# A change to a kernel

A Trainium2 kernel in Tile for eight cores. Each change is traced through the code before it is run; then its result is given, and at the end why.

## The inputs

From the reference program:

~~~python
kernel_name = 'mk_seq_preln_d1_jaxref_r4_cc7249'
~~~

The reference program's inputs, by name, type and shape, before any split over the cores:

~~~text
L0_attn_x: bfloat16 [16, 512, 256]
L0_attn_Wq: bfloat16 [256, 256]
L0_attn_bq: bfloat16 [256]
L0_attn_Wk: bfloat16 [256, 256]
L0_attn_bk: bfloat16 [256]
L0_attn_Wv: bfloat16 [256, 256]
L0_attn_bv: bfloat16 [256]
L0_attn_Wo: bfloat16 [256, 256]
L0_ffn_router_w: bfloat16 [8, 256]
L0_ffn_router_b: bfloat16 [8]
L0_ffn_temperature: bfloat16 [1]
L0_ffn_wg: bfloat16 [8, 256, 512]
L0_ffn_wp: bfloat16 [8, 256, 512]
L0_ffn_wo: bfloat16 [8, 512, 256]
~~~

## The kernel

This version passes the check below. Parts that the changes do not touch are left out, as marked.

~~~python
from concourse import bass, mybir
from concourse.masks import make_identity
from concourse.libnrt import PhysicalAddress, get_dma_mask_from_physical, logical_to_physical_core_id
FP = mybir.dt.float32
BF = mybir.dt.bfloat16
U32 = mybir.dt.uint32
A = mybir.ActivationFunctionType
O = mybir.AluOpType
X = mybir.AxisListType.X
CAP = 168
ROWS = 192
def input_shard_spec():
    return {"L0_attn_x": (("core_a", "core_b", "hbm"), None, None)}
def kernel(tc, ins, outs):
    nc = tc.nc
    v, s, g_, pe = nc.vector, nc.scalar, nc.gpsimd, nc.tensor
    x = ins["L0_attn_x"]
    out = outs[0]
    ALL = [list(range(8))]
    with tc.sbuf_pool(name="const", bufs=1) as cp, tc.sbuf_pool(name="work", bufs=2) as wp_, \
            tc.psum_pool(name="pm", bufs=2) as pm:
        ES = {mybir.EngineType.PE, mybir.EngineType.Activation, mybir.EngineType.DVE}
# ... lines 23 to 26 left out
        xs = cp.tile([128, 8, 256], BF, name="xs")
        wn = {}
        for nm in ("k", "q"):
            wn[nm] = cp.tile([128, 2, 256], BF, name="wn" + nm)
        def ldx(eng, c0, n):
            b = c0 // 4
            eng.dma_start(out=xs[:, c0:c0 + n, :], in_=x[b].rearrange("(c p) e -> p c e", p=128)[:, c0 - 4 * b:c0 - 4 * b + n, :])
        def ldw(eng, t, nm):
            eng.dma_start(out=t[:], in_=ins[nm][:, :].rearrange("(c p) e -> p c e", p=128))
# ... lines 36 to 39 left out
        wv_n = cp.tile([128, 2, 256], BF, name="wvn")
        bqk = cp.tile([4, 2, 4, 32], BF, name="bqk")
        bv = cp.tile([128, 256], BF, name="bv")
        ident = cp.tile([128, 128], BF, name="ident")
        make_identity(nc, ident[:])
        halfc = cp.tile([128, 4], FP, name="halfc")
# ... lines 46 to 50 left out
        warm = cp.tile([128, 4], FP, name="warm")
# ... lines 52 to 54 left out
        wo_n = cp.tile([128, 2, 256], BF, name="won")
        nc.sync.dma_start(out=wo_n[:], in_=ins["L0_attn_Wo"][:, :].rearrange("(c p) e -> p c e", p=128))
        rb = cp.tile([128, 8], BF, name="rb")
        nc.sync.dma_start(out=rb[:], in_=ins["L0_ffn_router_b"][:].partition_broadcast(128))
        tmp = cp.tile([128, 1], BF, name="tmp")
        nc.sync.dma_start(out=tmp[:], in_=ins["L0_ffn_temperature"][:].partition_broadcast(128))
        rw_n = cp.tile([8, 256], BF, name="rwn")
        nc.sync.dma_start(out=rw_n[:], in_=ins["L0_ffn_router_w"][:, :])
        xrT = []
        for b in range(2):
            t = cp.tile([128, 2, 512], BF, name=f"xrT{b}")
            nc.sync.dma_start_transpose(out=t[:], in_=x[b])
            xrT.append(t)
        wg = cp.tile([128, 8, 2, 512], BF, name="wg")
        wpp = cp.tile([128, 8, 2, 512], BF, name="wpp")
        wo = cp.tile([128, 8, 4, 256], BF, name="wo")
# ... lines 71 to 74 left out
        ohs = [[cp.tile([128, 4, 2, ROWS], BF, name=f"oh{b}{k}") for k in range(4)] for b in range(2)]
        hs = [cp.tile([128, 4, ROWS], BF, name=f"h{k}") for k in range(4)]
        ind = cp.tile([128, 4], FP, name="ind")
        sel4 = ident[:].rearrange("p (a b) -> p a b", a=4)
        augq = cp.tile([128, 512], BF, name="augq")
        augk = cp.tile([128, 512], BF, name="augk")
        v.memset(augq[:], 0.0)
        wT = {}
        for nm in ("k", "q"):
            wT[nm] = cp.tile([128, 2, 16, 32], BF, name="wT" + nm)
# ... lines 85 to 93 left out
        bqkf = {nm: cp.tile([128, 4], FP, name=f"bf{nm}") for nm in ("q", "k")}
        identf = cp.tile([128, 128], FP, name="identf")
        ones = cp.tile([128, 128], FP, name="ones")
        onesb = cp.tile([128, 128], BF, name="onesb")
        io8i = cp.tile([128, 8], mybir.dt.int32, name="io8i")
        io8 = cp.tile([128, 8], FP, name="io8")
        base8 = cp.tile([128, 8], FP, name="base8")
        triu = cp.tile([128, 128], BF, name="triu")
        ioci = cp.tile([128, CAP], mybir.dt.int32, name="ioci")
        ioc = cp.tile([128, CAP], BF, name="ioc")
# ... lines 104 to 121 left out
        invT = cp.tile([128, 1], FP, name="invT")
        sumrw = cp.tile([128, 8], FP, name="sumrw")
        rwT = cp.tile([128, 2, 8], BF, name="rwT")
        woT = cp.tile([128, 2, 272], BF, name="woT")
        wvT = cp.tile([128, 2, 256], BF, name="wvT")
        def mm(shape, dt=FP, nm="mm"):
            return pm.tile(list(shape), dt, name=nm, tag="mm")
        def prep_qk(nm, eng):
            pt = mm([128, 2, 256], BF)
            for c in range(2):
                for f in range(2):
                    pe.transpose(pt[:, c, 128 * f:128 * f + 128], wn[nm][:, f, 128 * c:128 * c + 128], ident[:])
            src = pt[:].rearrange("p c (h d) -> p c h d", h=16)
            (s.copy if eng is s else v.tensor_copy)(wT[nm][:, :, :, 0:16], src)
        def prep_v():
            pt = mm([128, 2, 256], BF)
            for c in range(2):
                for f in range(2):
                    pe.transpose(pt[:, c, 128 * f:128 * f + 128], wv_n[:, f, 128 * c:128 * c + 128], ident[:])
            v.tensor_copy(wvT[:], pt[:])
        def prep_o():
            pt = mm([128, 2, 256], BF)
            for c in range(2):
                for f in range(2):
                    pe.transpose(pt[:, c, 128 * f:128 * f + 128], wo_n[:, f, 128 * c:128 * c + 128], ident[:])
            v.tensor_copy(woT[:, :, 0:256], pt[:])
            ptr = mm([128, 2, 8], BF)
            for c in range(2):
                pe.transpose(ptr[:, c, :], rw_n[:, 128 * c:128 * c + 128], ident[0:8, 0:8])
            v.tensor_copy(rwT[:], ptr[:])
        def prep_r():
# ... lines 153 to 158 left out
            mh = wp_.tile([128, 2, 8], FP, name="mh")
# ... lines 160 to 165 left out
        def lnstats(src):
            st = wp_.tile([128, 4, 6], FP, name="st1")
            mv = wp_.tile([128, 4, 2], FP, name="mv1")
            rs = wp_.tile([128, 4], FP, name="rs1")
            for c in range(4):
                v.bn_stats(st[:, c, :], src[:, c, :])
                v.bn_aggr(mv[:, c, :], st[:, c, :])
            g_.tensor_scalar(rs[:], mv[:, :, 1], 1e-5, None, O.add)
            g_.tensor_tensor(rs[:], rs[:], halfc[:], O.pow)
            return mv, rs
        def lnapply(src, dst, mv, rs, eng):
            for c in range(4):
                eng.tensor_scalar(dst[:, c, :], src[:, c, :], mv[:, c, 0:1], rs[:, c:c + 1], O.subtract, O.mult)
        def tr_tok(src, dst, copy):
            pt = mm([128, 2, 512], BF)
            for e in range(2):
                for c in range(4):
                    pe.transpose(pt[:, e, 128 * c:128 * c + 128], src[:, c, 128 * e:128 * e + 128], ident[:])
            copy(dst[:], pt[:])
# ... lines 185 to 187 left out
        for b in range(2):
            qT.append(ap_.tile([128, 4, 512], BF, name=f"qt{b}"))
            kT.append(ap_.tile([128, 4, 512], BF, name=f"kt{b}"))
            va = ap_.tile([128, 4, 16, 32], BF, name=f"va{b}")
            vA.append(va)
            xT1.append(ap_.tile([128, 2, 512], BF, name=f"xT{b}"))
        def ln1(b, eng):
            xn = ap_.tile([128, 4, 256], BF, name="xn", bufs=1)
            src = xs[:, 4 * b:4 * b + 4]
            lnapply(src, xn, *lnstats(src), eng)
            return xn
        def qk(b, gi, nm, cuts=(0, 512), dst=None, xT=None):
            dst = (qT[b] if nm == "q" else kT[b])[:, gi, :] if dst is None else dst[:]
            xT = xT or xT1[b]
            ps = mm([128, 512])
            for c in range(2):
                pe.matmul(ps[:], wT[nm][:, c, 4 * gi:4 * gi + 4, :].rearrange("p a b -> p (a b)"), xT[:, c, :], start=c == 0, stop=c == 1)
            for lo, hi in zip(cuts, cuts[1:]):
                v.scalar_tensor_tensor(dst[:, lo:hi], ps[:, lo:hi], bqkf[nm][:, gi:gi + 1], aug[nm][:, lo:hi], O.add, O.add)
        def vproj(b, t2, dst=None, xT=None):
            dst, xT = dst or vA[b], xT or xT1[b]
            ps = mm([128, 2, 256])
            for t in range(2):
                for c in range(2):
                    pe.matmul(ps[:, t, :], xT[:, c, 128 * (2 * t2 + t):128 * (2 * t2 + t) + 128], wvT[:, c, :], start=c == 0, stop=c == 1)
            v.tensor_tensor(dst[:, 2 * t2:2 * t2 + 2, :, 0:16], ps[:].rearrange("p t (h d) -> p t h d", h=16),
                            bv[:].rearrange("p (h d) -> p h d", h=16).unsqueeze(1).to_broadcast([128, 2, 16, 16]), O.add)
        mine = [cp.tile([128, 1024], BF, name=f"mine{b}") for b in range(2)]
        rcp = cp.tile([128, 2, 4, 2, 8], FP, name="rcp")
        attk = [cp.tile([128, 4, 256], BF, name=f"attk{b}") for b in range(2)]
        def scores(u, pr):
            b, gi, kc = u
            ps = psc.tile([128, 2, 512], FP, name="ps", tag="ps")
            for j in range(2):
                r = 32 * (2 * pr + j)
                pe.matmul(ps[:, j, :], kT[b][r:r + 32, gi, 128 * kc:128 * kc + 128], qT[b][r:r + 32, gi, :],
                          start=True, stop=True, tile_position=(r, 0))
            return ps
        def expo(ps):
            p = ap_.tile([128, 2, 512], BF, name="p", bufs=15)
            s.activation(p[:], ps[:], A.Exp, scale=0.25)
            return p
        po = [None]
# ... lines 231 to 245 left out
        def wt(nm, shape=(128, 4, 8), dt=FP):
            return wp_.tile(list(shape), dt, name=nm)
        def b4(a):
            return a.unsqueeze(2).to_broadcast([128, 4, 8])
        def b8(a):
            return a.unsqueeze(1).to_broadcast([128, 4, 8])
        res = [None, None]
        state = [{}, {}]
        fl = cp.tile([128, 4], FP, name="fl")
        def after(b, tail):
            ev = v.tensor_copy
            def ev2(dst, src):
                s.copy(dst[:, 0], src[:, 0])
                v.tensor_copy(dst[:, 1], src[:, 1])
            st = state[b]
            def keep(key, make):
                if key not in st:
                    st[key] = make()
                return st[key]
            def s_att():
                st["aT"] = wp_.tile([128, 2, 512], BF, name="aT", bufs=1)
                tr_tok(attk[b], st["aT"], ev2 if tail else ev)
                keep("x1", lambda: wp_.tile([128, 4, 256], FP, name="x1"))
                keep("L", lambda: wt("L"))
                keep("st", lambda: wt("st", (128, 4, 6)))
                keep("mv", lambda: wt("mv", (128, 4, 2)))
                keep("rs", lambda: wt("rs", (128, 4)))
                keep("xn", lambda: wp_.tile([128, 4, 256], BF, name="xn2"))
            def s_wo(ts):
                def go():
                    for t in ts:
# ... lines 277 to 279 left out
                        for c in range(2):
                            pe.matmul(ps[:, 256:264], xrT[b][:, c, 128 * t:128 * t + 128], rwT[:, c, :], start=False, stop=c == 1 and not tail)
                        if tail:
                            pe.matmul(ps[:, 0:256], ident[:], xs[:, 4 * b + t, :], start=False, stop=True)
                            s.copy(st["x1"][:, t, :], ps[:, 0:256])
                        else:
                            v.tensor_tensor(st["x1"][:, t, :], ps[:, 0:256], xs[:, 4 * b + t, :], O.add)
                        v.tensor_reduce(st["L"][:, t, :], ps[:, 256:272].rearrange("p (a e) -> p e a", a=2), X, O.add)
                        if tail:
                            v.bn_stats(st["st"][:, t, :], ps[:, 0:256])
                            v.bn_aggr(st["mv"][:, t, :], st["st"][:, t, :])
                    for t in () if tail else ts:
                        v.bn_stats(st["st"][:, t, :], st["x1"][:, t, :])
                        v.bn_aggr(st["mv"][:, t, :], st["st"][:, t, :])
                return go
            def s_ln():
                mv, rs, L = st["mv"], st["rs"], st["L"]
                g_.tensor_scalar(rs[:], mv[:, :, 1], 1e-5, None, O.add)
                g_.tensor_tensor(rs[:], rs[:], halfc[:], O.pow)
                t1 = wt("t1")
                v.tensor_tensor(t1[:], b4(mv[:, :, 0]), b8(sumrw[:]), O.mult)
                v.tensor_tensor(L[:], L[:], t1[:], O.subtract)
                v.tensor_tensor(L[:], L[:], b4(rs[:]), O.mult)
                v.tensor_tensor(L[:], L[:], b8(rb[:]), O.add)
                rm = wt("rm", (128, 4))
                v.tensor_reduce(rm[:], L[:], X, O.max)
                v.tensor_tensor(L[:], L[:], b4(rm[:]), O.subtract)
                lnapply(st["x1"], st["xn"], mv, rs, g_)
                g_.tensor_tensor(st["x1"][:], st["x1"][:], st["xn"][:], O.add)
            def s_c1():
                pt = mm([8, 4, 128])
                for t in range(4):
                    pe.transpose(pt[:, t, :], st["L"][:, t, :], identf[:])
                keep("cm", lambda: wt("cm", (8, 1)))
                v.tensor_reduce(st["cm"][:], pt[:].rearrange("p a b -> p (a b)"), X, O.max)
            def s_c2():
                pcm = mm([128, 8])
                pe.matmul(pcm[:], st["cm"][:].to_broadcast([8, 128]), identf[0:8, 0:8], start=True, stop=True)
                L = st["L"]
                v.tensor_tensor(L[:], L[:], b8(pcm[:]), O.subtract)
                keep("K", lambda: wt("K"))
            def s_c3():
                L = st["L"]
                s.activation(st["K"][:], L[:], A.Exp, scale=invT[:])
                keep("r", lambda: wt("rsk", (128, 4)))
                keep("c", lambda: wt("csk", (128, 8)))
                keep("G", lambda: wt("G"))
                keep("R", lambda: wt("R", dt=BF))
                v.tensor_reduce(st["r"][:], st["K"][:], X, O.add)
                v.reciprocal(st["r"][:], st["r"][:])
                v.tensor_tensor(st["R"][:], st["K"][:], b4(st["r"][:]), O.mult)
            def s_it(it):
                def go():
                    K, r, c, G = st["K"], st["r"], st["c"], st["G"]
                    pc = mm([128, 8])
                    for t in range(4):
                        pe.matmul(pc[:], onesb[:], st["R"][:, t, :], start=t == 0, stop=t == 3)
                    v.reciprocal(c[:], pc[:])
                    v.tensor_tensor(G[:], K[:], b8(c[:]), O.mult)
                    if it < 2:
                        v.tensor_reduce(r[:], G[:], X, O.add)
                        v.reciprocal(r[:], r[:])
                        v.tensor_tensor(st["R"][:], K[:], b4(r[:]), O.mult)
                    else:
                        s_m()
                return go
            def s_m():
                r, G = st["r"], st["G"]
                v.tensor_tensor(G[:], G[:], b4(r[:]), O.mult)
                m8 = keep("m8", lambda: wt("m8"))
                ix = wt("ix", dt=U32)
                for t in range(4):
                    v.max(m8[:, t, :], G[:, t, :])
                for t in range(4):
                    v.max_index(ix[:, t, :], m8[:, t, :], G[:, t, :])
                ixf = wt("ixf", (128, 4, 2))
                v.tensor_copy(ixf[:], ix[:, :, 0:2])
                o1 = keep("o1", lambda: wt("o1"))
                m = keep("m", lambda: wt("m", dt=BF))
                v.tensor_tensor(o1[:], b8(io8[:]), b4(ixf[:, :, 0]), O.is_equal)
                v.tensor_tensor(m[:], b8(io8[:]), b4(ixf[:, :, 1]), O.is_equal)
                v.tensor_tensor(m[:], o1[:], m[:], O.add)
                st["oh"] = ohs[b]
            def s_top():
                m = st["m"]
                pr = mm([128, 4, 8])
                pe.matmul(pr[:], triu[:], m[:], start=True, stop=False)
                for d in range(1, 4):
                    pe.matmul(pr[:, d:4, :], onesb[:], m[:, 0:4 - d, :], start=False, stop=d == 3)
                rk = keep("rk", lambda: wt("rk"))
                v.scalar_tensor_tensor(rk[:], pr[:], 1.0, m[:], O.add, O.mult)
                v.tensor_scalar(rk[:], rk[:], -1.0, None, O.add)
                v.tensor_reduce(fl[:, 1 + b:2 + b], rk[:].rearrange("p a b -> p (a b)"), X, O.max)
                if b:
                    v.tensor_scalar(fl[:, 1:3], fl[:, 1:3], float(CAP), None, O.is_ge)
            def s_gates():
                G, m, m8 = st["G"], st["m"], st["m8"]
                q = wt("q", (128, 4))
                v.tensor_reduce(q[:], G[:], X, O.add)
                v.tensor_scalar(q[:], q[:], 1e-8, 1e-8, O.add, O.mult)
                v.tensor_tensor(q[:], q[:], m8[:, :, 0], O.add)
                v.tensor_tensor(q[:], q[:], m8[:, :, 1], O.add)
                v.reciprocal(q[:], q[:])
                gk = keep("gk", lambda: wt("gk", (128, 4, 2)))
                v.tensor_tensor(gk[:], m8[:, :, 0:2], q[:].unsqueeze(2).to_broadcast([128, 4, 2]), O.mult)
                gw = keep("gw", lambda: wt("gw", dt=BF))
                v.tensor_tensor(G[:], G[:], m[:], O.mult)
                v.tensor_tensor(gw[:], G[:], b4(q[:]), O.mult)
                keep("idx", lambda: wt("idx", (128, 2, 4), U32))
                v.tensor_scalar(keep("ov", lambda: wt("ov"))[:], st["rk"][:], float(CAP), None, O.is_ge)
                res[b] = (st["xn"], st["x1"], gw, st["oh"], st["idx"], gk)
            def rows_ops():
                pos, p1, rows = wt("pos"), wt("p1"), wt("rows", (128, 2, 4))
                rk, m, ov = st["rk"], st["m"], st["ov"]
                return [
                    lambda: v.tensor_tensor(pos[:], rk[:], b8(base8[:]), O.add),
                    lambda: v.scalar_tensor_tensor(pos[:], ov[:], 4096.0, pos[:], O.mult, O.add),
                    lambda: v.tensor_scalar(pos[:], pos[:], 4.0 * ROWS if b else 8.0 * ROWS, None, O.min),
                    lambda: v.tensor_tensor(p1[:], st["o1"][:], pos[:], O.mult),
                    lambda: v.tensor_tensor(pos[:], m[:], pos[:], O.mult),
                    lambda: v.tensor_reduce(rows[:, 0, :], p1[:], X, O.add),
                    lambda: v.tensor_reduce(rows[:, 1, :], pos[:], X, O.add),
                    lambda: v.tensor_tensor(rows[:, 1, :], rows[:, 1, :], rows[:, 0, :], O.subtract),
                    lambda: v.tensor_copy(st["idx"][:], rows[:]),
                ]
            def s_rows():
                for f in rows_ops():
                    f()
            st["rows_ops"] = rows_ops
            def oh_ops(k):
                return [lambda e=e, t=t: v.tensor_scalar(st["oh"][k][:, t, e, 0:CAP], ioc[:], st["rk"][:, t, 2 * k + e:2 * k + e + 1], None, O.is_equal)
                        for e in range(2) for t in range(4)]
            st["oh_ops"] = oh_ops
            def s_oh(k, v=v):
                def go():
                    for e in range(2):
                        for t in range(4):
                            v.tensor_scalar(st["oh"][k][:, t, e, 0:CAP], ioc[:], st["rk"][:, t, 2 * k + e:2 * k + e + 1], None, O.is_equal)
                return go
            wos = [s_wo(range(4))] if tail else [s_wo((0, 1)), s_wo((2, 3))]
            return [s_att] + wos + [s_ln, s_c1] + ([lambda: (s_c2(), s_c3())] if tail else [s_c2, s_c3]) + [s_it(i) for i in range(3)] + [s_top] + ([s_oh(0), s_gates, s_oh(3, g_), s_oh(1), s_oh(2)] if tail else
                    [s_oh(0), s_gates, s_oh(1, g_), s_oh(2, g_), s_oh(3)]) + [s_rows]
        tp_ = ptl = None
        def tm(shape, dt=FP):
            return ptl.tile(list(shape), dt, name="tm", tag="tm") if phase[0] else mm(shape, dt)
        phase = [0]
        def copy(dst, src):
            (s.copy if phase[0] else v.tensor_copy)(dst, src)
        yd = [nc.dram_tensor("yd0", [8 * ROWS + 1, 256], BF), nc.dram_tensor("yd1", [4 * ROWS + 1, 256], BF)]
        zrow = cp.tile([1, 256], BF, name="zrow")
        v.memset(zrow[:], 0.0)
        for b in range(2):
            nc.sync.dma_start(out=yd[b][(8 - 4 * b) * ROWS:(8 - 4 * b) * ROWS + 1, :], in_=zrow[:])
        class Sparse:
            def __init__(self, b):
                self.b = b
                self.xg, self.H, self.PO = {}, {}, {}
                self.xn, self.acc, self.gw, self.oh, self.idx, self.gk = res[b]
                self.ohf = [o[:].rearrange("p t e s -> p t (e s)") for o in self.oh]
            def gather(self, e):
                pgt = tm([128, 2, CAP])
                for d in range(2):
                    for t in range(4):
                        pe.matmul(pgt[:, d, :], self.xn[:, t, 128 * d:128 * d + 128], self.oh[e // 2][:, t, e % 2, 0:CAP], start=t == 0, stop=t == 3)
                xg = cp.tile([128, 2, CAP], BF, name="xg", bufs=6)
                self.xg[e] = xg
                return lambda: copy(xg[:], pgt[:])
            def gates(self):
                self.gs = tp_.tile([128, 12, 2], FP, name="gs")
                self.ohT = tp_.tile([128, 6, 512], BF, name="ohT")
                gsp = mm([128, 12, 2])
                for T in range(6, 12):
                    k = T // 3
                    for t in range(4):
                        pe.matmul(gsp[:, T, :], self.ohf[k][:, t, 128 * (T % 3):128 * (T % 3) + 128], self.gw[:, t, 2 * k:2 * k + 2], start=t == 0, stop=t == 3)
                return lambda: v.tensor_copy(self.gs[:, 6:12, :], gsp[:, 6:12, :])
            def gp(self, e, f2):
                if not f2:
                    self.H[e] = hs[e % 4]
                if not phase[0]:
                    for f in (2 * f2, 2 * f2 + 1):
                        ps = mm([128, 2, CAP])
                        for k, w in enumerate((wg, wpp)):
                            for c in range(2):
                                pe.matmul(ps[:, k, :], w[:, e, c, 128 * f:128 * f + 128], self.xg[e][:, c, :], start=c == 0, stop=c == 1)
                        rg = cp.tile([128, 2, CAP], BF, name="rg", bufs=3)
                        v.tensor_scalar(rg[:, 0, :], ps[:, 0, :], 0.0, None, O.max)
                        v.tensor_tensor(self.H[e][:, f, 0:CAP], ps[:, 1, :], rg[:, 0, :], O.mult)
                    return None
                pg = tm([128, 2, CAP])
                pp = tm([128, 2, CAP])
                for w, dst in ((wg, pg), (wpp, pp)):
                    for f in range(2):
                        for c in range(2):
                            pe.matmul(dst[:, f, :], w[:, e, c, 128 * (2 * f2 + f):128 * (2 * f2 + f) + 128], self.xg[e][:, c, :], start=c == 0, stop=c == 1)
                def ev():
                    rg = cp.tile([128, 2, CAP], BF, name="rg", bufs=3)
                    s.activation(rg[:], pg[:], A.Relu)
                    v.tensor_tensor(self.H[e][:, 2 * f2:2 * f2 + 2, 0:CAP], pp[:], rg[:], O.mult)
                return ev
            def trans(self, ep, half):
                tiles = (3 * ep + 1, 3 * ep + 2) if half else (3 * ep,)
                pT = mm([128, len(tiles), 512], BF)
                for k, T in enumerate(tiles):
                    for t in range(4):
                        pe.transpose(pT[:, k, 128 * t:128 * t + 128], self.ohf[ep][:, t, 128 * (T % 3):128 * (T % 3) + 128], ident[:])
                return lambda: v.tensor_copy(self.ohT[:, tiles[0] - 6:tiles[-1] - 5, :], pT[:])
            def yy(self, ep):
                if not ep:
                    self.Y = (tp_ if self.b else cp).tile([128, 12, 256], BF, name=f"Y{self.b}")
                y0, y1, y2 = tm([128, 256]), tm([128, 256]), tm([128, 256])
                H0, H1 = self.H[2 * ep], self.H[2 * ep + 1]
                for f in range(4):
                    pe.matmul(y0[:], H0[:, f, 0:128], wo[:, 2 * ep, f, :], start=f == 0, stop=f == 3)
                for f in range(4):
                    pe.matmul(y1[0:64, :], H0[:, f, 128:192], wo[:, 2 * ep, f, :], start=f == 0, stop=f == 3, tile_position=(0, 0))
                    pe.matmul(y1[64:128, :], H1[:, f, 0:64], wo[:, 2 * ep + 1, f, :], start=f == 0, stop=f == 3, tile_position=(0, 64))
                for f in range(4):
                    pe.matmul(y2[:], H1[:, f, 64:192], wo[:, 2 * ep + 1, f, :], start=f == 0, stop=f == 3)
                def ev():
                    T, Y = 3 * ep, self.Y
                    if not self.b or ep < 2:
                        for k, y in enumerate((y0, y1, y2)):
                            s.copy(Y[:, T + k, :], y[:])
                        nc.sync.dma_start(out=yd[self.b][128 * T:128 * T + 384, :].rearrange("(k p) d -> p k d", p=128), in_=Y[:, T:T + 3, :])
                        return
                    gs = self.gs
                    s.mul(Y[:, T, :], y0[:], gs[:, T, 0:1])
                    s.mul(Y[0:64, T + 1, :], y1[0:64, :], gs[0:64, T + 1, 0:1])
                    s.mul(Y[64:128, T + 1, :], y1[64:128, :], gs[64:128, T + 1, 1:2])
                    s.mul(Y[:, T + 2, :], y2[:], gs[:, T + 2, 1:2])
                return ev
            def out(self, t):
                return mine[self.b][:, 256 * t:256 * t + 256]
            def comb(self, t, last):
                if not last:
                    self.PO[t] = tm([128, 256])
                po = self.PO[t]
                for T in range(9, 12) if last else range(6, 9):
                    pe.matmul(po[:], self.ohT[:, T - 6, 128 * t:128 * t + 128], self.Y[:, T, :], start=T == 6, stop=T == 11)
                if not last:
                    return None
                return lambda: v.tensor_tensor(self.out(t), po[:], self.acc[:, t, :], O.add)
            def fetch(self):
                self.yg = tp_.tile([128, 2, 4, 256], BF, name="yg", bufs=2)
                for t in range(4):
                    for k in range(2):
                        g_.indirect_dma_start(out=self.yg[:, k, t, :], out_offset=None, in_=yd[self.b][:, :],
                                              in_offset=bass.IndirectOffsetOnAxis(ap=self.idx[:, k, t:t + 1], axis=0))
            def mix(self, t):
                acc, gk = self.acc[:, t, :], self.gk
                v.scalar_tensor_tensor(acc, self.yg[:, 0, t, :], gk[:, t, 0:1], acc, O.mult, O.add)
                v.scalar_tensor_tensor(acc if self.b else self.out(t), self.yg[:, 1, t, :], gk[:, t, 1:2], acc, O.mult, O.add)
        drip = []
        def run(seq, n=1):
            ev = None
            for f in seq:
                nev = f()
                if ev:
                    ev()
                ev = nev
                for _ in range(min(n, len(drip))):
                    drip.pop(0)()
                yield
            if ev:
                ev()
        def pieces_a(S):
            seq = [lambda: S.gather(0), lambda: S.gather(1)]
            for ep in range(4):
                for e in (2 * ep, 2 * ep + 1):
                    seq += [lambda e=e: S.gp(e, 0), lambda e=e: S.gp(e, 1)]
                    if e + 2 < 8:
                        seq.append(lambda e=e: S.gather(e + 2))
                    if e == 2 * ep and ep:
                        seq.append(lambda ep=ep: S.yy(ep - 1))
            return run(seq + [lambda: None, lambda: S.yy(3)])
        def pieces_b(S, Sa):
            seq = [lambda: S.gather(0), lambda: S.gather(1)]
            for ep in range(4):
                for e in (2 * ep, 2 * ep + 1):
                    seq += [lambda e=e: S.gp(e, 0), lambda e=e: S.gp(e, 1)]
                    if e == 2:
                        seq.append(lambda: S.yy(0))
                    if e == 4:
                        seq.append(S.fetch)
                    if e + 2 < 8:
                        seq.append(lambda e=e: S.gather(e + 2))
                    if e in (3, 4):
                        seq += [lambda e=e: Sa.mix(2 * e - 6), lambda e=e: Sa.mix(2 * e - 5)]
                    if e == 3:
                        seq += [S.gates, lambda: S.yy(1)]
                    if ep > 1:
                        seq.append(lambda ep=ep, e=e: S.trans(ep, e % 2))
            part = lambda t, last: lambda: S.comb(t, last)
            mix = lambda t: lambda: S.mix(t)
            seq += [lambda: S.yy(2), mix(0), part(0, 0), mix(1), lambda: S.yy(3), part(1, 0), part(0, 1), part(1, 1), part(2, 0), mix(2), part(2, 1),
                    part(3, 0), mix(3), part(3, 1)]
            return run(seq, 2)
        I32 = mybir.dt.int32
        flags = cp.tile([1, 4], I32, name="flags")
        def range_ops():
            r2 = rcp[:].rearrange("p a b c d -> p (a b c d)")
            return [
                lambda: v.tensor_reduce(fl[:, 0:1], r2, X, O.max),
                lambda: v.tensor_reduce(fl[:, 3:4], r2, X, O.min),
                lambda: v.tensor_scalar(fl[:, 0:1], fl[:, 0:1], 1e30, None, O.is_gt),
                lambda: v.tensor_scalar(fl[:, 3:4], fl[:, 3:4], 1e-30, None, O.is_lt),
                lambda: v.tensor_tensor(fl[:, 0:1], fl[:, 0:1], fl[:, 3:4], O.add),
                lambda: v.memset(fl[:, 3:4], 0.0),
            ]
        def s_flags():
            ps = mm([1, 8])
            pe.matmul(ps[:, 0:4], ones[:, 0:1], fl[:], start=True, stop=True)
            v.tensor_copy(flags[:], ps[:, 0:4])
            v.tensor_tensor(flags[:, 3:4], flags[:, 0:1], flags[:, 1:2], O.max)
            v.tensor_tensor(flags[:, 3:4], flags[:, 3:4], flags[:, 2:3], O.max)
        ALLE = [mybir.EngineType.PE, mybir.EngineType.Activation, mybir.EngineType.DVE, mybir.EngineType.Pool, mybir.EngineType.SP]
        def flag(ap, engines=ALLE):
            return nc.values_load(ap, engines=engines)
        def dense(b, e, fb, xT, gov):
            h = fb.tile([128, 4, 512], BF, name="fh")
            for f in range(4):
# ... lines 602 to 605 left out
                r = fb.tile([128, 512], BF, name="fr")
                s.activation(r[:], pg[:], A.Relu)
                v.tensor_tensor(h[:, f, :], pp[:], r[:], O.mult)
            acc = res[b][1]
            for t in range(4):
                y = tm([128, 256])
                for f in range(4):
                    pe.matmul(y[:], h[:, f, 128 * t:128 * t + 128], wo[:, e, f, :], start=f == 0, stop=f == 3)
                v.scalar_tensor_tensor(acc[:, t, :], y[:], gov[:, t, e:e + 1], acc[:, t, :], O.mult, O.add)
        def mend_overflow(b, fb):
            st = state[b]
            xT = fb.tile([128, 2, 512], BF, name=f"fxT{b}")
            tr_tok(st["xn"], xT, v.tensor_copy)
            gov = fb.tile([128, 4, 8], FP, name=f"fgov{b}")
            v.tensor_tensor(gov[:], st["gw"][:], st["ov"][:], O.mult)
            cnt = fb.tile([1, 8], I32, name=f"fcnt{b}")
            ps = mm([1, 8])
            for t in range(4):
                pe.matmul(ps[:], ones[:, 0:1], st["ov"][:, t, :], start=t == 0, stop=t == 3)
            v.tensor_copy(cnt[:], ps[:])
            for e in range(8):
                with tc.If(flag(cnt[0:1, e:e + 1]) > 0):
                    dense(b, e, fb, xT, gov)
        def mend_softmax(fb):
            q1, k1 = fb.tile([128, 512], BF, name="fq"), fb.tile([128, 512], BF, name="fk")
            va, xT = fb.tile([128, 4, 16, 32], BF, name="fva"), fb.tile([128, 2, 512], BF, name="fxT")
            p, pT = fb.tile([128, 512], BF, name="fp"), fb.tile([128, 4, 128], BF, name="fpT")
            mx, rc, xn = fb.tile([128, 1], FP, name="fmx"), fb.tile([128, 1], FP, name="frc"), fb.tile([128, 4, 256], BF, name="fxn")
            v.memset(va[:, :, :, 16:32], 1.0)
            for b in range(2):
                src = xs[:, 4 * b:4 * b + 4]
                lnapply(src, xn, *lnstats(src), v)
                tr_tok(xn, xT, v.tensor_copy)
                for t2 in range(2):
                    vproj(b, t2, va, xT)
                for gi in range(4):
                    qk(b, gi, "q", dst=q1, xT=xT)
                    qk(b, gi, "k", dst=k1, xT=xT)
                    for i in range(4):
                        h, r = 4 * gi + i, 32 * i
                        for t in range(4):
                            sc = tm([128, 512])
                            pe.matmul(sc[:], q1[r:r + 32, 128 * t:128 * t + 128], k1[r:r + 32, :], start=True, stop=True, tile_position=(r, 0))
                            v.tensor_reduce(mx[:], sc[:], X, O.max)
                            v.tensor_scalar(mx[:], mx[:], -0.25, None, O.mult)
                            s.activation(p[:], sc[:], A.Exp, scale=0.25, bias=mx[:])
                            pt = mm([128, 4, 128], BF)
                            for k in range(4):
                                pe.transpose(pt[:, k, :], p[:, 128 * k:128 * k + 128], ident[:])
                            v.tensor_copy(pT[:], pt[:])
                            o = mm([128, 32])
                            for k in range(4):
                                pe.matmul(o[:], pT[:, k, :], va[:, k, h, :], start=k == 0, stop=k == 3)
                            v.reciprocal(rc[:], o[:, 16:17])
                            v.tensor_scalar(attk[b][:, t, 16 * h:16 * h + 16], o[:, 0:16], rc[:], None, O.mult)
            for b in range(2):
                for f in after(b, True):
                    f()
            for _ in pieces_a(SA[0]):
                pass
            s_flags()
        def mend():
            with tc.sbuf_pool(name="fb", bufs=1) as fb:
                with tc.If(flag(flags[0:1, 0:1]) > 0):
                    mend_softmax(fb)
                for b in range(2):
                    with tc.If(flag(flags[0:1, 1 + b:2 + b]) > 0):
                        mend_overflow(b, fb)
        def prelude():
            xn = ap_.tile([128, 4, 256], BF, name="xn", bufs=1)
            st = wp_.tile([128, 4, 6], FP, name="st0")
            mv = wp_.tile([128, 4, 2], FP, name="mv0")
            rs = wp_.tile([128, 4], FP, name="rs0")
            nb = wp_.tile([128, 4], FP, name="nb0")
# ... lines 680 to 694 left out
            for hf in range(2):
# ... lines 696 to 699 left out
                c += 1
                s.activation(xn[:, c, :], xs[:, c, :], A.Identity, bias=nb[:, c:c + 1], scale=rs[:, c:c + 1])
                for c in (2 * hf, 2 * hf + 1):
                    for e in range(2):
                        pe.transpose(pt[:, e, 128 * c:128 * c + 128], xn[:, c, 128 * e:128 * e + 128], ident[:])
                if not hf:
                    for k, nm in enumerate(("q", "k")):
                        v.tensor_copy(bqkf[nm][:], pb[:, k, :])
            v.tensor_copy(xT1[0][:, 0, :], pt[:, 0, :])
            s.copy(xT1[0][:, 1, :], pt[:, 1, :])
            prep_v()
            qk(0, 0, "q")
# ... lines 712 to 716 left out
        def at(n, f):
            bg.setdefault(n, []).append(f)
        xnb = []
        jobs = [lambda: qk(0, 1, "q"), lambda: qk(0, 1, "k"), lambda: vproj(0, 0), lambda: vproj(0, 1),
# ... lines 721 to 724 left out
        slot = [0, 1, 2, 3, 4, 5, 6, 7, 8, 9, 10, 10, 11, 12, 13, 14, 15, 18, 21, 22, 24]
        for n, f in zip(slot, jobs):
            at(n, f)
        at(1, lambda: xnb.append(ln1(1, g_)))
        SA = []
        stages = after(0, False)
        mid = {25: stages.pop(6)}
        bg.setdefault(24, []).insert(0, stages.pop(5))
        for n, f in zip((18, 19, 20, 21, 23, 25, 26, 27, 28, 28, 29, 28, 28), stages):
            at(n, f)
        pa = []
        def start_a():
            SA.append(Sparse(0))
            pa.append(pieces_a(SA[0]))
        at(29, start_a)
        for n in range(30, 32):
# ... lines 741 to 744 left out
        pts = {}
        for n, u in enumerate(units):
            ps = [expo(pend[0])]
            mid.get(n, lambda: None)()
            ps.append(expo(pend[1]))
            pts.setdefault(n // 4, []).append(ps)
            if n + 1 < len(units):
                pend = [scores(units[n + 1], 0), scores(units[n + 1], 1)]
            if n >= 4:
                m, q = n // 4 - 1, n % 4
                for q in ((2 * q, 2 * q + 1) if q < 2 else ()) if m == 3 else (q,):
                    pv(m, q, pts[m])
            for f in bg.get(n, []):
# ... lines 758 to 765 left out
        def send_all():
            with tc.collective(replica_groups=ALL, shared_outs=[e[:] for e in every], sems=8) as cc:
                for arm in tc.SwitchCoreId([mybir.EngineType.Pool, mybir.EngineType.SP], n=256):
# ... lines 769 to 774 left out
                    if me:
                        for k in range(8):
                            cc.remote_dma(every[k][:, me - 1, :], quarter(k), remote_sem=cc.sems[k],
                                          pid=to.pnc, routing_id=to.rid, dma_engine_mask=masks[me])
                    else:
                        cc.wait_entry_barrier(synchronizes=[])
                        to_out = out.rearrange("(r b) (t p) d -> b t p r d", b=2, p=128)
# ... lines 782 to 785 left out
                            nc.sync.dma_start(out=to_out[k // 4, k % 4, :, 1:], in_=every[k][:])
        ev_cm = tc.sbuf_pool(name="ev", bufs=1, reuse_waits="tile")
        ev_ = ev_cm.__enter__()
        every = [ev_.tile([128, 7, 256], BF, name=f"every{k}") for k in range(8)]
        gen = pa[0]
        next(gen)
        chain = after(1, True)
        chain.insert(10, s_flags)
        chain, rest = chain[:-4], chain[-4:]
        for i, (f, k) in enumerate(zip(chain, (2, 1, 5, 2, 2, 2, 2, 4, 2, 1, 0, 1))):
            f()
            if i == 1:
                stages[-2]()
                drip += range_ops()
                drip += state[0]["rows_ops"]()
            for _ in range(k):
                next(gen, None)
        for _ in gen:
            pass
        rest[0]()
        assert not drip
        def finish():
            nonlocal tp_
            drip.extend(state[1]["oh_ops"](1) + state[1]["oh_ops"](2) + state[1]["rows_ops"]())
            with tc.sbuf_pool(name="tail", bufs=1, reuse_waits="tile") as tp_:
                SA[0].fetch()
                for _ in pieces_b(Sparse(1), SA[0]):
                    pass
        with tc.If(flag(flags[0:1, 3:4]) > 0, preferred_fallthrough_block=False) as cmp:
            mend()
            finish()
        with cmp.Else():
            finish()
        ordered.__exit__(None, None, None)
        send_all()
        pt_cm.__exit__(None, None, None)
        ev_cm.__exit__(None, None, None)
~~~

## The check

Each version is built for the chip and then run in the instruction-level simulator with its race detector on. The run must end, and the outputs must be finite and agree with the reference within bounds. A version can fail by a data race, a semaphore race, a deadlock, NaN or inf, wrong values, a read of memory that it has not written, or a refusal by the build. The simulator fills memory that was never written with NaN and refuses most reads of bytes that still belong to an earlier tile. Tile gives a tile its slot at its first write; tiles of one tag take their slots in the order in which the code first writes them, while other ready work may be reordered; a deadlock over slots is found when the kernel is built.

## Change 1, to the kernel above

~~~diff
--- before.py
+++ after.py
@@ -372,22 +372,29 @@
                 v.tensor_reduce(fl[:, 1 + b:2 + b], rk[:].rearrange("p a b -> p (a b)"), X, O.max)
                 if b:
                     v.tensor_scalar(fl[:, 1:3], fl[:, 1:3], float(CAP), None, O.is_ge)
+            def gates_ops():
+                G, m, m8 = st["G"], st["m"], st["m8"]
+                q, gm = wt("q", (128, 4)), wt("gm")
+                gk = keep("gk", lambda: wt("gk", (128, 4, 2)))
+                gw = keep("gw", lambda: wt("gw", dt=BF))
+                keep("idx", lambda: wt("idx", (128, 2, 4), U32))
+                ov = keep("ov", lambda: wt("ov"))
+                res[b] = (st["xn"], st["x1"], gw, st["oh"], st["idx"], gk)
+                return [
+                    lambda: v.tensor_reduce(q[:], G[:], X, O.add),
+                    lambda: v.tensor_tensor(gm[:], G[:], m[:], O.mult),
+                    lambda: v.tensor_scalar(q[:], q[:], 1e-8, 1e-8, O.add, O.mult),
+                    lambda: v.tensor_scalar(ov[:], st["rk"][:], float(CAP), None, O.is_ge),
+                    lambda: v.tensor_tensor(q[:], q[:], m8[:, :, 0], O.add),
+                    lambda: v.tensor_tensor(q[:], q[:], m8[:, :, 1], O.add),
+                    lambda: v.reciprocal(q[:], q[:]),
+                    lambda: v.tensor_tensor(gk[:], m8[:, :, 0:2], q[:].unsqueeze(2).to_broadcast([128, 4, 2]), O.mult),
+                    lambda: v.tensor_tensor(gw[:], gm[:], b4(q[:]), O.mult),
+                ]
             def s_gates():
-                G, m, m8 = st["G"], st["m"], st["m8"]
-                q = wt("q", (128, 4))
-                v.tensor_reduce(q[:], G[:], X, O.add)
-                v.tensor_scalar(q[:], q[:], 1e-8, 1e-8, O.add, O.mult)
-                v.tensor_tensor(q[:], q[:], m8[:, :, 0], O.add)
-                v.tensor_tensor(q[:], q[:], m8[:, :, 1], O.add)
-                v.reciprocal(q[:], q[:])
-                gk = keep("gk", lambda: wt("gk", (128, 4, 2)))
-                v.tensor_tensor(gk[:], m8[:, :, 0:2], q[:].unsqueeze(2).to_broadcast([128, 4, 2]), O.mult)
-                gw = keep("gw", lambda: wt("gw", dt=BF))
-                v.tensor_tensor(G[:], G[:], m[:], O.mult)
-                v.tensor_tensor(gw[:], G[:], b4(q[:]), O.mult)
-                keep("idx", lambda: wt("idx", (128, 2, 4), U32))
-                v.tensor_scalar(keep("ov", lambda: wt("ov"))[:], st["rk"][:], float(CAP), None, O.is_ge)
-                res[b] = (st["xn"], st["x1"], gw, st["oh"], st["idx"], gk)
+                for f in gates_ops():
+                    f()
+            st["gates_ops"] = gates_ops
             def rows_ops():
                 pos, p1, rows = wt("pos"), wt("p1"), wt("rows", (128, 2, 4))
                 rk, m, ov = st["rk"], st["m"], st["ov"]
@@ -444,15 +451,12 @@
                 xg = cp.tile([128, 2, CAP], BF, name="xg", bufs=6)
                 self.xg[e] = xg
                 return lambda: copy(xg[:], pgt[:])
-            def gates(self):
-                self.gs = tp_.tile([128, 12, 2], FP, name="gs")
-                self.ohT = tp_.tile([128, 6, 512], BF, name="ohT")
-                gsp = mm([128, 12, 2])
-                for T in range(6, 12):
-                    k = T // 3
-                    for t in range(4):
-                        pe.matmul(gsp[:, T, :], self.ohf[k][:, t, 128 * (T % 3):128 * (T % 3) + 128], self.gw[:, t, 2 * k:2 * k + 2], start=t == 0, stop=t == 3)
-                return lambda: v.tensor_copy(self.gs[:, 6:12, :], gsp[:, 6:12, :])
+            def weigh(self):
+                self.ohg = [tp_.tile([128, 4, 2, ROWS], BF, name=f"ohg{k}") for k in (2, 3)]
+                self.ohT = tp_.tile([128, 4, 6, 128], BF, name="ohT")
+                for t in range(4):
+                    for k in (2, 3):
+                        g_.tensor_tensor(self.ohg[k - 2][:, t], self.oh[k][:, t], self.gw[:, t, 2 * k:2 * k + 2].unsqueeze(2).to_broadcast([128, 2, ROWS]), O.mult)
             def gp(self, e, f2):
                 if not f2:
                     self.H[e] = hs[e % 4]
@@ -477,13 +481,11 @@
                     s.activation(rg[:], pg[:], A.Relu)
                     v.tensor_tensor(self.H[e][:, 2 * f2:2 * f2 + 2, 0:CAP], pp[:], rg[:], O.mult)
                 return ev
-            def trans(self, ep, half):
-                tiles = (3 * ep + 1, 3 * ep + 2) if half else (3 * ep,)
-                pT = mm([128, len(tiles), 512], BF)
-                for k, T in enumerate(tiles):
-                    for t in range(4):
-                        pe.transpose(pT[:, k, 128 * t:128 * t + 128], self.ohf[ep][:, t, 128 * (T % 3):128 * (T % 3) + 128], ident[:])
-                return lambda: v.tensor_copy(self.ohT[:, tiles[0] - 6:tiles[-1] - 5, :], pT[:])
+            def trans(self, t):
+                pT = mm([128, 6, 128], BF)
+                for T in range(6):
+                    pe.transpose(pT[:, T, :], self.ohg[T // 3][:, t].rearrange("p e s -> p (e s)")[:, 128 * (T % 3):128 * (T % 3) + 128], ident[:])
+                return lambda: s.copy(self.ohT[:, t], pT[:])
             def yy(self, ep):
                 if not ep:
                     self.Y = (tp_ if self.b else cp).tile([128, 12, 256], BF, name=f"Y{self.b}")
@@ -498,16 +500,10 @@
                     pe.matmul(y2[:], H1[:, f, 64:192], wo[:, 2 * ep + 1, f, :], start=f == 0, stop=f == 3)
                 def ev():
                     T, Y = 3 * ep, self.Y
+                    for k, y in enumerate((y0, y1, y2)):
+                        s.copy(Y[:, T + k, :], y[:])
                     if not self.b or ep < 2:
-                        for k, y in enumerate((y0, y1, y2)):
-                            s.copy(Y[:, T + k, :], y[:])
                         nc.sync.dma_start(out=yd[self.b][128 * T:128 * T + 384, :].rearrange("(k p) d -> p k d", p=128), in_=Y[:, T:T + 3, :])
-                        return
-                    gs = self.gs
-                    s.mul(Y[:, T, :], y0[:], gs[:, T, 0:1])
-                    s.mul(Y[0:64, T + 1, :], y1[0:64, :], gs[0:64, T + 1, 0:1])
-                    s.mul(Y[64:128, T + 1, :], y1[64:128, :], gs[64:128, T + 1, 1:2])
-                    s.mul(Y[:, T + 2, :], y2[:], gs[:, T + 2, 1:2])
                 return ev
             def out(self, t):
                 return mine[self.b][:, 256 * t:256 * t + 256]
@@ -516,7 +512,7 @@
                     self.PO[t] = tm([128, 256])
                 po = self.PO[t]
                 for T in range(9, 12) if last else range(6, 9):
-                    pe.matmul(po[:], self.ohT[:, T - 6, 128 * t:128 * t + 128], self.Y[:, T, :], start=T == 6, stop=T == 11)
+                    pe.matmul(po[:], self.ohT[:, t, T - 6, :], self.Y[:, T, :], start=T == 6, stop=T == 11)
                 if not last:
                     return None
                 return lambda: v.tensor_tensor(self.out(t), po[:], self.acc[:, t, :], O.add)
@@ -554,6 +550,9 @@
                         seq.append(lambda ep=ep: S.yy(ep - 1))
             return run(seq + [lambda: None, lambda: S.yy(3)])
         def pieces_b(S, Sa):
+            part = lambda t, last: lambda: S.comb(t, last)
+            mix = lambda t: lambda: S.mix(t)
+            tr = lambda t: lambda: S.trans(t)
             seq = [lambda: S.gather(0), lambda: S.gather(1)]
             for ep in range(4):
                 for e in (2 * ep, 2 * ep + 1):
@@ -567,13 +566,11 @@
                     if e in (3, 4):
                         seq += [lambda e=e: Sa.mix(2 * e - 6), lambda e=e: Sa.mix(2 * e - 5)]
                     if e == 3:
-                        seq += [S.gates, lambda: S.yy(1)]
-                    if ep > 1:
-                        seq.append(lambda ep=ep, e=e: S.trans(ep, e % 2))
-            part = lambda t, last: lambda: S.comb(t, last)
-            mix = lambda t: lambda: S.mix(t)
-            seq += [lambda: S.yy(2), mix(0), part(0, 0), mix(1), lambda: S.yy(3), part(1, 0), part(0, 1), part(1, 1), part(2, 0), mix(2), part(2, 1),
-                    part(3, 0), mix(3), part(3, 1)]
+                        seq += [S.weigh, lambda: S.yy(1)]
+                    if e == 6:
+                        seq.append(tr(0))
+            seq += [mix(0), lambda: S.yy(2), mix(1), lambda: S.yy(3), tr(1), part(0, 0), part(0, 1), tr(2), mix(2), part(1, 0), part(1, 1), tr(3), mix(3), part(2, 0), part(2, 1),
+                    part(3, 0), part(3, 1)]
             return run(seq, 2)
         I32 = mybir.dt.int32
         flags = cp.tile([1, 4], I32, name="flags")
@@ -792,7 +789,8 @@
         chain = after(1, True)
         chain.insert(10, s_flags)
         chain, rest = chain[:-4], chain[-4:]
-        for i, (f, k) in enumerate(zip(chain, (2, 1, 5, 2, 2, 2, 2, 4, 2, 1, 0, 1))):
+        chain[-1] = lambda: drip.extend(state[1]["gates_ops"]())
+        for i, (f, k) in enumerate(zip(chain, (2, 1, 5, 2, 2, 2, 2, 4, 2, 1, 0, 0))):
             f()
             if i == 1:
                 stages[-2]()
@@ -803,7 +801,8 @@
         for _ in gen:
             pass
         rest[0]()
-        assert not drip
+        while drip:
+            drip.pop(0)()
         def finish():
             nonlocal tp_
             drip.extend(state[1]["oh_ops"](1) + state[1]["oh_ops"](2) + state[1]["rows_ops"]())
~~~

### Trace

1. The hunks, in order.
   - `gates_ops` splits `s_gates` into nine callables. The new tile is `gm`, tag "gm" in `wp_`, and G is no longer overwritten.
   - `gates` (tiles `gs`, `gsp`) gives way to `weigh`: tiles `ohg2` and `ohg3`, with `ohT` reshaped to [128,4,6,128].
   - `trans` works per token tile into `pT` [128,6,128], tag "mm", and is evacuated by `s.copy`.
   - The `yy` ev copies unscaled for every ep.
   - `comb` indexes `ohT[:, t, T - 6, :]`.
   - `pieces_b` is reordered.
   - `chain[-1]` is replaced, the last count goes from 1 to 0, and the assert becomes a draining loop.

2. Is `chain[-1]` really the gates stage? `after(1, True)` yields s_att, s_wo, s_ln, s_c1, c2+c3, it0, it1, it2, s_top, s_oh(0), s_gates, s_oh(3), s_oh(1), s_oh(2), s_rows. Inserting `s_flags` at 10 puts s_gates at 11 and s_oh(3) at 12. Cutting four from 16 leaves 0..11, so the last entry is s_gates and `rest[0]` is `s_oh(3, g_)`. The zip has 12 counts.

3. Does the drip still run in a usable order? At i == 1, 6 + 9 = 15 callables enter. The counts for i = 1..7 are 1, 5, 2, 2, 2, 2, 4, which gives 18 pops, so all 15 are traced before `s_flags` at i = 10 reads `fl`. At i = 11 nine gate callables enter. `pieces_a` has 2 + 16 + 6 + 3 + 2 = 29 steps; the printed lines spend 1 + 23, so, if no left-out line advances `pieces_a`, five pops follow in `for _ in gen`, and `while drip` issues the last four. The ninth writes `gw`. All are traced before `finish`.

4. The nine callables themselves. `q` goes reduce, scale, two adds, reciprocal, then `gk`. `gm` is written second and read ninth. `ov` reads `rk` from s_top at i = 8, and `m8`, `m` and `G` come from `s_m` inside it2. Each name is bound when the list is built, and `res[1]` is set then too, before `Sparse(1)`. For b = 0, `s_gates` runs the list at once, so `state[0]["rows_ops"]()` finds `st["ov"]`. No printed line reads the masked G afterwards: `mend_overflow` takes `st["gw"]` and `st["ov"]`. In `mend_softmax`, re-running `after` gets further `q` and `gm` tiles, whose earlier readers have already been traced; the kept tiles remain the same objects.

5. `weigh` reads `self.oh[2]`, `self.oh[3]` and `self.gw`. Are they written by then? `finish` drips oh_ops(1), oh_ops(2) and rows_ops: 8 + 8 + 9 = 25, two per step after the step's own call. Steps: 0, 1 gather; e=0: 2–4; e=1: 5–7; e=2: 8–11; e=3: gp 12, 13, gather 14, mix 15, 16, weigh 17, yy(1) 18. Before step 17 there have been 34 pop chances, so all 25 are done. `oh[3]` was written by `rest[0]`. The first gather that needs `oh[1]` is step 4, after 8 pops; the first that needs `oh[2]` is step 11, after 22.

6. Could columns CAP..ROWS of the one-hots be unwritten? `s_oh` fills 0:168, while `weigh` reads all 192. The removed `trans` read `self.ohf[ep]` for ep 2 and 3 over the same 384 columns, so the set of bytes read is not wider. Their initial write lies in left-out lines.

7. Operands of the Pool multiply: out `ohg[:, t]` is [128,2,192], in0 is [128,2,192], and in1 is [128,2] unsqueezed and broadcast to [128,2,192]. All are bf16 in SBUF. The Trainium skill's GPSIMD page bars PSUM for this engine, and none is touched. That page also warns that consecutive Pool instructions do not order different Q7 cores. Here every read of `oh[3]` by partition p follows a write by the core owning p, and the dependence is a tracked tile access in any case.

8. `trans(t)`: six 128×128 bf16 transposes land at 256-byte steps, 1536 bytes within one bank. The PSUM page's pairing rule for 2-byte transposes is met: unit step, even runs, 4-byte starts. The input for T = 0, 2, 3, 5 is columns 0:128, 256:384, 0:128, 256:384 of `ohg2` or `ohg3`, contiguous after the merge. `s.copy` reads PSUM and writes SBUF, and both sides are [128,6,128].

9. Do deferred evacuations precede their readers? tr(0) is step 30; its copy is traced after step 31. The tail is mix0, yy2, mix1, yy3, tr1, part(0,0), part(0,1), tr2, mix2, part(1,0), part(1,1), tr3, mix3, part(2,0), and so on.
   - The yy2 copies follow mix1 and the yy3 copies follow tr1, so Y[6..11] is traced before part(0,0).
   - The tr1 copy follows part(0,0), before part(1,0).
   - The tr2 copy follows mix2, before part(2,0). The tr3 copy follows mix3, before part(3,0).
   - Each mix(t) precedes the ev of part(t,1) that reads `acc`. fetch, step 21, precedes every mix of S and follows all 25 drips that write `idx`.

10. Can PSUM slots starve? Each `trans` takes one "mm" tile, and no second "mm" tile is allocated before its copy. For "tm", yy2 holds three while mix1 takes none; yy3 holds three while tr1 takes an "mm" instead; then single PO tiles follow. Earlier peaks, such as gp(2,1) with yy(0) at five, are unchanged.

11. Arithmetic: a weighted one-hot column holds `gw` at one place and zero elsewhere, so its transpose carries the bf16 gate exactly and `ohT.T @ Y` applies it per token. The removed scaling used the same bf16 `gw` on the slot side. Expert indices 2k, 2k+1 match `ohf[k]`, and T//3 = 0, 1 maps to k = 2, 3. `y1` is copied in whole, with both halves written by matmuls. The accumulation still starts at T == 6 and stops at 11.

12. Space: tail becomes ohg 6144 + ohT 6144 + Y1 6144 + yg 8192 = 26624 bytes, up about 6 KiB. Adding `every` at 28672 gives 55296. The printed `ap_` tiles are p 30720, qt and kt 16384, va 8192, xT 4096 and xn 2048, together 61440. Those cannot coexist with `every` and the roughly 124 KB of printed `cp` tiles plus the `fb` tiles inside 208 KiB, so `ap_` must be closed by then and its room exceeds the new need. `gm` adds 256 bytes in `wp_`. The full total cannot be formed because of left-out lines.

13. Weighing: the riskiest new access is the Pool read of `oh[2]` and `gw` in `weigh`. It is closed by `while drip: drip.pop(0)()` for `gw`, and by the 25 drips being exhausted before step 17 for `oh[2]`. Shapes, banks and evacuation order all closed, and the space question leans firmly towards fitting. The forecast is that the version passes, with a small residue for unseen lines and allocation.

Verdict before the run: it passes the check (chance of passing: 88 in 100).

### Result

The version passed the check.

## Why change 1 passed

A near version read memory that it had not written, or went out of bounds:

~~~text
concourse.bass_interp.WorkerFailure: Worker process crashed during simulation: 1 (exit code 1), 2 (exit code 1), 3 (exit code 1), 4 (exit code 1), 5 (exit code 1), 6 (exit code 1), 7 (exit code 1), 8 (exit code 1)
Worker 1 raised RuntimeError: Attempt to read data for sbuf tensor oh12_177 (id: 30) accessed memory that's partially uninitialized
(The other workers' errors are in this exception's `raised`, and on stderr.)
~~~

From that version to this one:

~~~diff
--- before.py
+++ after.py
@@ -567,5 +567,5 @@
                         seq += [lambda e=e: Sa.mix(2 * e - 6), lambda e=e: Sa.mix(2 * e - 5)]
                     if e == 3:
-                        seq.append(lambda: S.yy(1))
+                        seq += [S.weigh, lambda: S.yy(1)]
                     if e == 6:
                         seq.append(tr(0))
@@ -809,7 +809,5 @@
             with tc.sbuf_pool(name="tail", bufs=1, reuse_waits="tile") as tp_:
                 SA[0].fetch()
-                S = Sparse(1)
-                S.weigh()
-                for _ in pieces_b(S, SA[0]):
+                for _ in pieces_b(Sparse(1), SA[0]):
                     pass
         with tc.If(flag(flags[0:1, 3:4]) > 0, preferred_fallthrough_block=False) as cmp:
~~~

The weak point is `weigh`. It runs on Pool and reads `self.oh[2]`, whose columns 0:CAP for the second batch are, unless `mend_softmax` has run the stages again, written only by the `oh_ops(2)` callables that `finish` puts into `drip`. They execute nothing until `run` pops them, two per step.

`seq += [S.weigh, lambda: S.yy(1)]` puts `weigh` at step 17, after up to 34 pops, so all 25 callables are already traced. `self.oh[3]` comes from `rest[0]`, and `self.gw` from the gate callables that `while drip:` empties before `finish`.

The near version called `S.weigh()` before iterating `pieces_b`, when none of the 25 had been popped. Its first product takes k = 2, the tile named `oh12`, and the message names `oh12_177` as partially uninitialized. "Partially" likely means that left-out lines set the columns from CAP to ROWS.

The deciding rule comes from the code, confirmed by the message: a queued callable writes only when popped, and a tile read depends for its data only on writes traced before it.

The gates stay right because `trans` transposes the weighted one-hots and `comb` multiplies them with unscaled `Y`.

On a chip. No chip run of this version is shown, and a pass in the simulator leaves that open.

The trace in hindsight. The forecast was right. Step 5 decided it: 8 + 8 + 9 callables, two pops per step, `weigh` at step 17. Step 13 then named the very read that failed in the near version. 

Four steps lean on left-out lines. Step 3's "five pops follow" assumes that the hidden background body around `range(30, 32)` does not advance `pieces_a`; the `while drip` loop drains the rest either way. Step 6 leaves the first write of columns 168 to 191 open, step 10 assumes that `phase` is set during the tail, and step 12 cannot form the full total. The pass settles for the build and simulator that the tail pool fits, that those columns are written and that no slot deadlock arises.

To carry over. When work moves from eager code into a queue drained a few items per step, count the pops traced before every reader of each queued write, and check that a reader placed ahead of the drain loop needs none of them.
